# A change to a kernel

A Trainium2 kernel in raw Bass. Each change is traced through the code before it is run; then its result is given, and at the end why.

## The inputs

The reference program's inputs, by name, type and shape:

~~~text
x: float32 [4, 1024, 256]
ctx_768: float32 [4, 77, 192]
mask_BxS2_bf1: bool [4, 77]
L0_xattn_Wq: float32 [256, 256]
L0_xattn_bq: float32 [256]
L0_xattn_Wk: float32 [192, 256]
L0_xattn_bk: float32 [256]
L0_xattn_Wv: float32 [192, 256]
L0_xattn_bv: float32 [256]
L0_xattn_Wo: float32 [256, 256]
L0_xattn_bo: float32 [256]
L0_ffn_w_gate: float32 [768, 256]
L0_ffn_w_up: float32 [768, 256]
L0_ffn_w_down: float32 [256, 768]
L1_xattn_g_norm: float32 [256]
L1_xattn_null_kv: float32 [2, 64]
L1_xattn_Wq: float32 [256, 1024]
L1_xattn_Wkv: float32 [192, 2048]
L1_xattn_Wout: float32 [1024, 256]
L1_xattn_g_out: float32 [256]
L1_ffn_W: float32 [8, 256, 256]
L1_ffn_b: float32 [8, 256]
L1_ffn_Wg: float32 [8, 256]
L1_ffn_bg: float32 [8]
~~~

## The kernel

This version passes the check below. Parts that the changes do not touch are left out, as marked.

~~~python
from contextlib import ExitStack
import concourse.bass as bass
from concourse import mybir
from concourse.alu_op_type import AluOpType as ALU
F32 = mybir.dt.float32
F32R = mybir.dt.float32r
I16 = mybir.dt.int16
U16 = mybir.dt.uint16
U8 = mybir.dt.uint8
ACT = mybir.ActivationFunctionType
AX = mybir.AxisListType
RMAX = bass.bass_isa.ReduceOp.max
P = 128
B, SEQ, D = 4, 1024, 256
NKEY, CD = 77, 192
H = 16
NT = B * SEQ // P
TPB = SEQ // P
KT = D // P
# ... lines 20 to 31 left out
NE = 8
# ... lines 33 to 38 left out
class At:
    def __init__(self, t0, i=None):
        self.t0, self.i = t0, i
    def __add__(self, k):
        return At(self.t0 + k, self.i)
    def of(self, f):
        if self.i is None:
            return f(self.t0)
        return self.i * (f(self.t0 + 2) - f(self.t0)) + f(self.t0)
    @property
    def n(self):
        return self.t0 if self.i is None else self.i * 2 + self.t0
    @property
    def batch(self):
        return self.n // TPB
    @property
    def p(self):
        return self.t0 % 2
    def ok(self):
        return 0 <= self.t0 < NT
# ... lines 59 to 66 left out
class Slots:
    def __init__(self, order, place):
        self.banks, self.last, held = {}, {}, {}
# ... lines 70 to 73 left out
    def bank(self, kind, t, k=0):
        return self.banks[kind, t.t0, k]
    def before(self, kind, t, k=0):
        last = self.last[kind, t.t0, k]
# ... lines 78 to 97 left out
def _program(nc, stack, x, ctx_kv, mask, w, out):
    sem = Sems(nc)
    def sbuf(st, name, shape, dt=F32):
        return st.enter_context(nc.sbuf_tensor(name, shape, dt))
    xs = sbuf(stack, "xs", [P, NT * D])
    ident = sbuf(stack, "ident", [P, P])
# ... lines 104 to 112 left out
    s_vw, s_go = stack.enter_context(nc.semaphore("vw")), stack.enter_context(nc.semaphore("gout"))
    nneg = sbuf(stack, "nneg", [P, B])
    vscr = nc.dram_tensor("vw_scratch", (H, KP, B * D), F32, kind="Internal").ap()
# ... lines 116 to 119 left out
    ffnw = FfnWeights(nc, until_ffn, att0, sem, sbuf, ident)
    fw = dict(wTh=ffnw.wTh, wTl=ffnw.wTl, dTh=ffnw.dTh, dTl=ffnw.dTl)
    pr = Prepare0(att0, sem, sbuf, w, ctx_kv, cscr, mscr, nneg, s_id, ident, mhalf)
# ... lines 123 to 126 left out
    fold, down = ffn(nc, sem, old, sbuf, xs, dict(fw, ident=ident, hmean=hmean, hrstd=hrstd, hamax=hamax, w=w, cscr=cscr, vscr=vscr, kscr=kscr, mscr=mscr,
# ... lines 128 to 130 left out
    mw = MoeWeights(nc, sem, fold, w, ident)
    att = attention1(nc, sem, down, xt, dict(ident=ident, mhalf=mhalf, nneg=nneg, s_vw=s_vw, s_go=s_go, vscr=vscr,
                                             fold=fold, mw=mw))
    experts = moe(nc, sem, att, xs, xt, col, dict(w, ident=ident, mhalf=mhalf, mw=mw), out)
    finish(nc, down, att, experts)
class Stage:
    def __init__(self, sync, tensor, scalar, gpsimd, vector, **sems):
        self.sync, self.tensor, self.scalar, self.gpsimd, self.vector = sync, tensor, scalar, gpsimd, vector
        self.sems = sems
def steps(program, n=None):
    if n is None:
        for _ in program:
            pass
    else:
        for _ in range(n):
            next(program)
def finish(nc, down, att, experts):
    with nc.Block() as block:
        @block.sync
        def _(sp):
            down.sync(sp)
            att.sync(sp)
            experts.sync(sp)
        @block.tensor
        def _(pe):
            d, a, m = down.tensor(pe), att.tensor(pe), experts.tensor(pe)
# ... lines 157 to 159 left out
            steps(a, 1)
            steps(d, 1)
            steps(a, 1)
# ... lines 163 to 169 stand in the diff
        @block.scalar
        def _(act):
            d, a, m = down.scalar(act), att.scalar(act), experts.scalar(act)
            steps(d)
            steps(a, 5 + NT - 2)
# ... lines 175 to 180 left out
        def _(pool):
            a, m = att.gpsimd(pool), experts.gpsimd(pool)
            steps(a, 5 + NT - 3)
# ... lines 184 to 214 left out
class Prepare0:
    def __init__(self, st, sem, sbuf, w, ctx_kv, cscr, mscr, nneg, s_id, ident, mhalf):
        self.w, self.ctx_kv, self.cscr, self.s_id, self.ident, self.mhalf = w, ctx_kv, cscr, s_id, ident, mhalf
# ... lines 218 to 270 left out
    def masks(self, dve, part):
        mb, nm, nneg, s_nv = self.mb, self.nm, self.nneg, self.s_nv
        if part == 1:
            dve.tensor_scalar(nm[:], mb[:], -1.0, 1.0, ALU.mult, ALU.add).then_inc(s_nv, 1)
            dve.tensor_reduce(nneg[:], mb[:, :, 0:NKEY], AX.X, ALU.add).then_inc(s_nv, 1)
# ... lines 276 to 291 left out
    def selectors(self, pool):
        s_id, hsel2, psel = self.s_id, self.hsel2[:].rearrange("p r h -> p (r h)"), self.psel
        pool.memset(self.ident[:], 0.0).then_inc(s_id, 1)
# ... lines 295 to 395 left out
class FoldedKeys:
# ... lines 397 to 400 left out
        self.raw = self.place("k_raw", [P, KT, SW])
# ... lines 402 to 408 left out
        self.high, self.low = [high0, high1], [low0, low1]
# ... lines 410 to 431 left out
    def high_half(self, act, k):
        act.wait_ge(self.s_kr, 32)
        act.copy(self.high[0][:, k, :], self.raw[:, k, :]).then_inc(self.s_kh, 1)
# ... lines 435 to 456 left out
        self.w, self.cscr, self.kscr, self.vscr, self.mscr, self.ident = w, cscr, kscr, vscr, mscr, ident
# ... lines 458 to 465 left out
        self.nc, part = nc, KT * FI * 4
# ... lines 467 to 482 left out
        self.s_gs, self.s_T, self.s_Te = s("p_gs"), s("p_T"), s("p_Te")
# ... lines 484 to 539 left out
        last = pe.transpose(self.query_bank(m, k), self.wq[m // 2 % 2][:, k, m % 2 * P:(m % 2 + 1) * P],
                            self.ident[:])
# ... lines 542 to 629 left out
def attention0(nc, sem, sbuf, xt, col, c):
# ... lines 631 to 636 left out
    s_xT, s_xTe, s_q, s_qe, s_S = s("xT"), s("xTe"), s("q"), s("qe"), s("S")
    s_xin = [s(f"xin{b}") for b in range(B)]
    s_mx, s_clip, s_sh, s_P = s("mx"), s("clip"), s("sh"), s("P")
    s_PT, s_PTe, s_PV, s_rec, s_O = s("PT"), s("PTe"), s("PV"), s("rec"), s("O")
    s_oT, s_oTe, s_y, s_xb, s_x1 = s("oT"), s("oTe"), s("y"), s("xb"), s("x1")
    s_st2, s_ag2, s_ve2, s_rs2, s_h, s_am = s("st2"), s("ag2"), s("ve2"), s("rs2"), s("h"), s("am")
# ... lines 643 to 653 left out
    with ExitStack() as st:
        ps = [st.enter_context(nc.psum_tensor(f"a0_ps{i}", [P, 512], F32)) for i in range(8)]
        S, R, X, PV, M = ps[0:2], ps[2:5], ps[5], ps[6], ps[7]
# ... lines 657 to 674 left out
        with nc.Block() as block:
# ... lines 676 to 691 left out
            def _(pe):
# ... lines 693 to 709 left out
                def body(t):
# ... lines 711 to 739 left out
                    if old.ok():
                        pe.wait_ge(s_O, old.of(lambda n: n + 1))
                        if not t.ok():
                            pe.wait_ge(s_PTe, 3 * NT)
# ... lines 744 to 747 left out
                    if t.t0 == NT - 2:
                        pe.wait_ge(s_clip, 4 * NT)
# ... lines 750 to 753 left out
                    if new.ok():
                        pe.wait_ge(s_xTe, new.of(lambda n: n + 1))
                        if new.t0 == 0:
                            pe.wait_ge(pr.s_wq, 16)
                        if new.t0 >= 5:
                            pe.wait_ge(s_x1, new.of(lambda n: n - 4))
# ... lines 760 to 768 left out
                    if old.ok():
# ... lines 770 to 774 left out
                        else:
                            pe.wait_ge(s_x1, old.of(lambda n: n))
# ... lines 777 to 779 left out
                        last.then_inc(s_y, 1)
                    if t.ok():
                        if t.t0 >= 1:
                            pe.wait_ge(s_O, t.of(lambda n: n))
                        for k, js in enumerate(PTS):
                            pe.wait_ge(s_PTe, t.of(lambda n: 3 * n + k + 1))
# ... lines 786 to 799 left out
            def _(act):
                def body(t):
                    new, old, nxt = t + 3, t + -1, t + 2
                    def probs(k):
                        js = PTS[k]
                        act.wait_ge(s_PT, t.of(lambda n: 3 * n + k + 1))
                        act.copy(PTs[t.p][:, js[0]:js[-1] + 1, :].rearrange("p j n -> p (j n)"),
                                 R[k][:, 0:len(js) * P]).then_inc(s_PTe, 1)
# ... lines 808 to 812 left out
                    if new.ok():
# ... lines 814 to 818 left out
                        act.copy(xnT[new.p][:].rearrange("p k n -> p (k n)"), X[:, 0:D]).then_inc(s_xTe, 1)
# ... lines 820 to 825 left out
                    if old.ok():
                        if old.t0 >= 2:
                            act.wait_ge(s_y, old.of(lambda n: n - 1))
                        act.copy(oT[old.p][:].rearrange("p k n -> p (k n)"), R[2][:, D:2 * D]).then_inc(s_oTe, 1)
                    if new.ok():
                        act.wait_ge(s_q, new.of(lambda n: n + 1))
                        if new.t0 >= 2:
                            act.wait_ge(s_S, new.of(lambda n: 4 * (n - 1)))
# ... lines 834 to 880 left out
            def _(dve):
                def body(t):
                    a = t + 2
                    if a.ok():
                        if a.t0 >= 2:
                            dve.wait_ge(s_PT, a.of(lambda n: 3 * (n - 1)))
                        def clip(g):
                            dve.wait_ge(s_S, a.of(lambda n: 4 * n + g + 1))
                            dve.tensor_scalar(U[a.p][:, g * QW:(g + 1) * QW], S[sb[g]][:, 0:QW], CLAMP, -CLAMP, ALU.min,
                                              ALU.max).then_inc(s_clip, 1)
                        def neg_top(g):
                            dve.wait_ge(s_clip, a.of(lambda n: 4 * n + g + 1))
                            dve.tensor_reduce(mx[a.p][:, 4 * g:4 * g + 4],
                                              U[a.p][:, g * QW:(g + 1) * QW].rearrange("p (h k) -> p h k", k=KP),
                                              AX.X, ALU.max, negate=True).then_inc(s_mx, 1)
# ... lines 896 to 906 left out
                    if old.ok():
                        dve.wait_ge(s_y, old.of(lambda n: n + 1))
                        dve.wait_ge(s_xb, old.of(lambda n: n + 1))
                        dve.tensor_tensor(xt(old), M[:, 0:D], xt(old), ALU.add).then_inc(s_x1, 1)
                    if b.ok():
# ... lines 912 to 914 left out
                        if old.ok():
                            dve.wait_ge(s_x1, old.of(lambda n: n + 1))
                        dve.tensor_scalar(xn[b.p][:], xt(b), xag[:, b.p, 0:1], xrs[:, b.p:b.p + 1],
                                          ALU.subtract, ALU.mult).then_inc(s_xn, 1)
                    if old.ok():
                        if not b.ok():
                            dve.wait_ge(s_x1, old.of(lambda n: n + 1))
                        dve.bn_stats(st2[:, old.p, :], xt(old)).then_inc(s_st2, 1)
                    if new.ok():
                        if new.t0 % TPB == 0:
                            dve.wait_ge(s_xin[new.t0 // TPB], 16)
# ... lines 926 to 948 left out
                    if old.ok():
# ... lines 950 to 952 left out
                        dve.tensor_scalar(hb[:, old.p, :], xt(old), yag[:, old.p, 0:1], None,
                                          ALU.subtract).then_inc(s_h, 1)
                        dve.tensor_copy(col(c["hmean"], old), yag[:, old.p, 0:1])
                        dve.wait_ge(s_h, old.of(lambda n: n + 1))
# ... lines 957 to 967 left out
                for t in range(FIRST + 2, LAST + 1):
                    if t in VALUES:
                        pr.finish_values(dve, VB[VALUES[t]], VALUES[t])
                    body(At(t))
                    if t in QUANT:
                        fw.quantise(dve, *QUANT[t])
                    if t == NT - 3:
# ... lines 975 to 982 left out
                dve.wait_ge(s_am, NT)
                dve.wait_ge(s_rs2, NT)
                dve.tensor_tensor(c["hamax"][:], c["hamax"][:], c["hrstd"][:], ALU.mult)
    return S
def attention1(nc, sem, down, xt, c):
# ... lines 988 to 991 left out
    s_xT, s_xTe, s_xl, s_S, s_mx, s_E = s("xT"), s("xTe"), s("xl"), s("S"), s("mx"), s("E")
    s_sm, s_den, s_rec, s_N, s_PT, s_PTe = s("sm"), s("den"), s("rec"), s("N"), s("PT"), s("PTe")
    s_y, s_y2, s_st2, s_ag2, s_ve2, s_rs2 = s("y"), s("y2"), s("st2"), s("ag2"), s("ve2"), s("rs2")
    s_h, s_yg, s_x1 = s("h"), s("yg"), s("x1")
# ... lines 996 to 1002 stand in the diff
    FIRST, LAST = -5, NT + 1
    with ExitStack() as st:
        ps = [st.enter_context(nc.psum_tensor(f"a1_ps{i}", [P, 512], F32)) for i in range(8)]
        S, X, R, Y = ps[0:3], ps[3], ps[4:7], ps[7]
# ... lines 1007 to 1020 left out
        rc = [place(f"a1_rc{i}", [P, H]) for i in range(2)]
        st2 = place("a1_st2", [P, 2, 6])
        yag = place("a1_yag", [P, 2, 2])
# ... lines 1024 to 1031 stand in the diff
            return S[(4 * a.t0 + g) % 3]
        assert fold.at <= fold.limit
        def sync(sp):
            sp.wait_ge(fold.s_kl, KT)
# ... lines 1036 to 1038 left out
            for b in range(1, B):
                sp.wait_ge(s_vl, 4 * b)
                fold.load_raw(sp, b, s_kr)
                if b == 1:
                    sp.wait_ge(s_dn, NT)
                    mw.load_experts(sp)
                sp.wait_ge(s_kl, 4 * b)
                fold.load_values(sp, b)
                if b == 1:
                    mw.load_rows(sp)
        def tensor(pe):
            def scores(a, g):
                if 4 * a.t0 + g >= 3:
                    pe.wait_ge(s_E, 4 * a.t0 + g - 2)
                if a.t0 == 0 and g == 0:
                    pe.wait_ge(fold.s_kl, KT)
                if a.t0 % TPB == 0 and a.t0 >= TPB and g == 0:
                    pe.wait_ge(s_kl, 4 * a.batch)
                n = 0
                for x_, k_ in ((xnT, fold.high), (xnl, fold.high), (xnT, fold.low)):
                    for k in range(KT):
                        last = pe.matmul(
                            bank(a, g)[:, 0:QW], x_[a.p][:, k, :],
# ... lines 1062 to 1064 left out
                last.then_inc(s_S, 1)
            def probs_T(t, k):
                if k == 0:
                    pe.wait_ge(s_N, t.of(lambda n: n + 1))
                if k == 0 and t.t0 == 0:
# ... lines 1070 to 1075 stand in the diff
            def body(t):
                nxt, new = t + 2, t + 3
                if t.ok():
                    probs_T(t, 0)
                    probs_T(t, 1)
                if nxt.ok():
                    pe.wait_ge(s_xTe, nxt.of(lambda n: n + 1))
                    pe.wait_ge(s_xl, nxt.of(lambda n: n + 1))
# ... lines 1084 to 1093 stand in the diff
                    last.then_inc(s_xT, 1)
                if nxt.ok():
# ... lines 1096 to 1105 stand in the diff
                    if t.t0 >= 1:
                        pe.wait_ge(s_y2, t.of(lambda n: n))
                    vh, vl = fold.vhigh[t.batch % 2], fold.vlow[t.batch % 2]
                    n = 0
                    for p_, v_, ready in ((PTs, vh, s_PTe), (PTs, vl, None), (PTl, vh, s_PTl)):
                        for k, js in enumerate(PTS):
                            if ready is not None:
                                pe.wait_ge(ready, t.of(lambda n: 3 * n + k + 1))
                            for j in js:
                                last = pe.matmul(Y[:, 0:D], p_[t.p][:, j, :], v_[:, j, :],
# ... lines 1116 to 1123 stand in the diff
        def scalar(act):
            def probs(t, k):
                js = PTS[k]
                act.wait_ge(s_PT, t.of(lambda n: 3 * n + k + 1))
                act.copy(PTs[t.p][:, js[0]:js[-1] + 1, :].rearrange("p j n -> p (j n)"),
                         R[k][:, 0:len(js) * P]).then_inc(s_PTe, 1)
            def exps(a, g):
# ... lines 1131 to 1133 left out
                for h in range(4 * g, 4 * g + 4):
                    last = act.activation(U[a.p][:, h * KP:(h + 1) * KP],
                                          bank(a, g)[:, (h % 4) * KP:(h % 4 + 1) * KP], ACT.Exp,
                                          bias=mx[a.p][:, h:h + 1])
                last.then_inc(s_E, 1)
            def body(t):
                a, b, c_ = t + 2, t + 3, t + -1
                if t.ok():
                    if t.t0 >= 2:
# ... lines 1143 to 1148 stand in the diff
                    act.wait_ge(s_y, c_.of(lambda n: n + 1))
                    if c_.t0 >= 2:
                        act.wait_ge(s_x1, c_.of(lambda n: n - 1))
                    act.copy(yb[c_.p][:], Y[:, 0:D]).then_inc(s_y2, 1)
                if b.ok():
                    act.wait_ge(s_xT, b.of(lambda n: n + 1))
# ... lines 1155 to 1167 stand in the diff
                    if b == 1:
                        act.wait_ge(s_dn, NT)
                    if b >= 2:
                        act.wait_ge(s_S, 4 * TPB * (b - 1))
                fold.high_quarter(act, b, q).then_inc(s_kh, 1)
            def value_high(b, q):
                if q == 0:
                    act.wait_ge(s_vw, 16 * b + 16)
                    if b >= 2:
                        act.wait_ge(s_y, TPB * (b - 1))
                fold.value_high(act, b, q).then_inc(s_vh, 1)
            for t in range(FIRST, LAST + 1):
                body(At(t))
# ... lines 1181 to 1183 left out
                if t in SPLIT:
                    high(*SPLIT[t])
                if t in VSPLIT:
                    value_high(*VSPLIT[t])
                yield
        def gpsimd(pool):
# ... lines 1190 to 1193 left out
            def body(t):
# ... lines 1195 to 1206 left out
                if a.ok():
                    pool.wait_ge(s_h, a.of(lambda n: n + 1))
                    pool.tensor_tensor(yb[a.p][:], yb[a.p][:], fold.gout[:], ALU.mult).then_inc(s_yg, 1)
                    pool.wait_ge(s_yg, a.of(lambda n: n + 1))
                    pool.tensor_tensor(xt(a), xt(a), yb[a.p][:], ALU.add).then_inc(s_x1, 1)
            for t in range(FIRST, LAST + 1):
                if t == 1:
                    pool.wait_ge(s_dn, NT)
# ... lines 1215 to 1218 left out
        def vector(dve):
            def remainder(a):
                dve.wait_ge(s_xTe, a.of(lambda n: n + 1))
                if a.t0 >= 2:
                    dve.wait_ge(s_S, a.of(lambda n: 4 * (n - 1)))
                dve.tensor_tensor(xnl[a.p][:].rearrange("p k n -> p (k n)"), X[:, 0:D],
                                  xnT[a.p][:].rearrange("p k n -> p (k n)").bitcast(F32),
                                  ALU.subtract).then_inc(s_xl, 1)
            def sums(a):
                dve.wait_ge(s_E, a.of(lambda n: 4 * n + 4))
                dve.tensor_reduce(sm[a.p][:], heads(U[a.p])[:, :, 0:NKEY + 1], AX.X, ALU.add).then_inc(s_sm, 1)
# ... lines 1230 to 1235 left out
            def body(t):
                a = t + 2
                def top(g):
                    if a.ok():
                        if g == 0 and a.t0 >= 2:
                            dve.wait_ge(s_E, a.of(lambda n: 4 * n - 4))
                        dve.wait_ge(s_S, a.of(lambda n: 4 * n + g + 1))
                        dve.tensor_reduce(mx[a.p][:, 4 * g:4 * g + 4],
                                          bank(a, g)[:, 0:QW].rearrange("p (h k) -> p h k", k=KP),
                                          AX.X, ALU.max, negate=True).then_inc(s_mx, 1)
                def probs(k):
                    js = PTS[k]
                    if t.ok():
                        dve.wait_ge(s_PTe, t.of(lambda n: 3 * n + k + 1))
                        dve.tensor_tensor(PTl[t.p][:, js[0]:js[-1] + 1, :].rearrange("p j n -> p (j n)"),
                                          R[k][:, 0:len(js) * P],
                                          PTs[t.p][:, js[0]:js[-1] + 1, :].rearrange("p j n -> p (j n)").bitcast(F32),
                                          ALU.subtract).then_inc(s_PTl, 1)
# ... lines 1254 to 1256 left out
                top(1)
                if t.ok() and t.t0 >= 2:
                    dve.wait_ge(s_y, t.of(lambda n: n - 1))
# ... lines 1260 to 1269 stand in the diff
                    if b.t0 >= 2:
# ... lines 1271 to 1280 stand in the diff
                    dve.bn_stats(st2[:, old.p, :], yb[old.p][:]).then_inc(s_st2, 1)
                if new.ok():
                    dve.wait_ge(s_x2, new.t0 + 1)
# ... lines 1284 to 1288 left out
                if done.ok():
                    dve.wait_ge(s_rs2, done.of(lambda n: n + 1))
                    dve.tensor_scalar(yb[done.p][:], yb[done.p][:], yag[:, done.p, 0:1], yrs[:, done.p:done.p + 1],
                                      ALU.subtract, ALU.mult).then_inc(s_h, 1)
# ... lines 1293 to 1304 left out
            def low(b, q):
                dve.wait_ge(s_kh, 4 * (b - 1) + q + 1)
                fold.low_quarter(dve, b, q).then_inc(s_kl, 1)
            def value_low(b, q):
                dve.wait_ge(s_vh, 4 * b + q + 1)
                fold.value_low(dve, b, q).then_inc(s_vl, 1)
            for t in range(FIRST, LAST + 1):
                body(At(t))
                if t in (FIRST + 2, FIRST + 3):
                    for q in range(2):
                        value_low(0, 2 * (t - FIRST - 2) + q)
                if t in SPLIT:
                    low(*SPLIT[t])
# ... lines 1318 to 1324 stand in the diff
        self.wh = nc.alloc_sbuf_tensor_at("m_wh", [P, KT, EW + 2 * NE], F32R, offset=fold.base)
        self.wl = nc.alloc_sbuf_tensor_at("m_wl", [P, KT, EW], F32R, offset=fold.base + 2 * fold.size)
        assert KT * (EW + 2 * NE) * 4 <= 2 * fold.size
        at = fold.end
        self.raw = nc.alloc_sbuf_tensor_at("m_raw", [P, NE, 2, D], F32, offset=at)
        at += NE * 2 * D * 4
        self.rg = nc.alloc_sbuf_tensor_at("m_rg", [NE, D], F32, offset=at)
        self.braw = nc.alloc_sbuf_tensor_at("m_braw", [96, D], F32, offset=at + D * 4)
        self.be = nc.alloc_sbuf_tensor_at("m_be", [96, D], F32R, offset=at + 2 * D * 4)
        self.bg = nc.alloc_sbuf_tensor_at("m_bg", [P, NE], F32, offset=at + 3 * D * 4)
        self.end = at + 3 * D * 4 + NE * 4
        self.base, self.EW, self.w, self.ident = fold.base, EW, w, ident
        self.s_in = [sem(f"mw_in{i}") for i in range(3)]
        self.s_c, self.s_T, self.s_h, self.s_l = sem("mw_c"), sem("mw_T"), sem("mw_h"), sem("mw_l")
        self.s_z, self.s_b = sem("mw_z"), sem("mw_b")
    def load_experts(self, sp):
        w = self.w
        for h in range(2):
            sp.dma_start(self.raw[:, 4 * h:4 * h + 4].rearrange("p e m d -> p (e m) d"),
                         w["L1_ffn_W"][4 * h:4 * h + 4].rearrange("e (m p) d -> p (e m) d", p=P)
                         ).then_inc(self.s_in[h], 16)
    def load_rows(self, sp):
        w = self.w
        sp.dma_start(self.rg[:], w["L1_ffn_Wg"]).then_inc(self.s_in[2], 16)
        sp.wait_ge(self.s_z, 1)
# ... lines 1350 to 1361 stand in the diff
        act.wait_ge(self.s_c, 64)
        act.copy(self.be[:], self.braw[:]).then_inc(self.s_b, 1)
    def bias_low(self, dve):
# ... lines 1365 to 1389 stand in the diff
        self.at = nc.sbuf_base
        self.wTh = sbuf(keep, "wTh", [P, 2, KT, FI], F32R)
        self.wTl = sbuf(keep, "wTl", [P, 2, KT, FI], F32R)
        self.dTh = sbuf(keep, "dTh", [P, FI // P, D], F32R)
        self.dTl = sbuf(keep, "dTl", [P, FI // P, D], F32R)
        self.ident = ident
        self.HB = FI // 32
        self.raw = [sbuf(temp, f"f_raw{i}", [P, 2 * FI]) for i in range(3)]
# ... lines 1398 to 1403 left out
    def load(self, sp, w):
        for i, n in enumerate(("L0_ffn_w_up", "L0_ffn_w_gate", "L0_ffn_w_down")):
            sp.dma_start(self.raw[i][:].rearrange("p (m n) -> p m n", n=w[n].shape[1]),
# ... lines 1407 to 1427 left out
    def to_float(self, act, i, h):
        act.wait_ge(self.s_q, 2 * i + h + 1)
        act.copy(self.raw[i][:, h * FI:(h + 1) * FI], self.wq[i][:, h * FI:(h + 1) * FI]).then_inc(self.s_f, 1)
# ... lines 1431 to 1440 left out
    def part(self, n, high):
        n, h = n // 2, n % 2
        i, m = n // 3, 2 * (n % 3)
        if i < 2:
            return (self.wTh if high else self.wTl)[:, i, h, m * P:(m + 2) * P]
        return (self.dTh if high else self.dTl)[:, m + h, :]
    def transpose(self, pe, bank, n):
        pe.wait_ge(self.s_wd, 2 * (n // 6) + 2)
        for j, src in enumerate(self.blocks(n)):
            last = pe.transpose(bank[:, D + j * P:D + (j + 1) * P], src, self.ident[:])
        last.then_inc(self.s_wT, 1)
    def high(self, act, bank, n):
        act.copy(self.part(n, True), bank[:, D:2 * D]).then_inc(self.s_wh, 1)
# ... lines 1454 to 1457 left out
def ffn(nc, sem, retired, sbuf, xs, c):
# ... lines 1459 to 1473 left out
    s_hs, s_b = [s("hs0"), s("hs1")], [s("b0"), s("b1")]
# ... lines 1475 to 1481 left out
    with ExitStack() as st:
# ... lines 1483 to 1490 left out
        ps = [st.enter_context(nc.psum_tensor(f"f_ps{i}", [P, 512], F32)) for i in range(8)]
        T, R, Y = ps[0:2], ps[2:6], ps[4:8]
# ... lines 1493 to 1538 left out
        def load_h(sp, t):
            for i, h_ in enumerate((bh, bl)):
                sp.wait_ge(s_hs[t.p], t.of(lambda n: 32 * (n // 2 + 1)))
                sp.dma_start(h_[t.p][:].rearrange("p k n -> p (k n)").bitcast(F32),
                             hscr[bass.ds(t.n * 2 + i, 1)].rearrange("u p n -> p (u n)")
                             ).then_inc(s_b[t.p], 16)
# ... lines 1545 to 1585 left out
        with nc.Block() as block:
# ... lines 1587 to 1600 left out
            def _(dve):
# ... lines 1602 to 1608 left out
                dve.tensor_reduce(loc[:, 0:1], c["hamax"][:], AX.X, ALU.max).then_inc(s_loc, 1)
# ... lines 1610 to 1645 left out
                dve.tensor_reduce(loc[:, 1:2], amt[:], AX.X, ALU.max).then_inc(s_loc, 1)
# ... lines 1647 to 1708 left out
        with nc.Block() as block:
# ... lines 1710 to 1888 left out
            def _(dve):
# ... lines 1890 to 1905 left out
                dve.tensor_reduce(loc[:, 2:3], amu[:], AX.X, ALU.max).then_inc(s_loc, 1)
                dve.wait_ge(s_am2, NU)
                dve.tensor_reduce(loc[:, 3:4], am2[:], AX.X, ALU.max).then_inc(s_loc, 1)
# ... lines 1909 to 1937 left out
                dve.tensor_reduce(loc[:, 4:5], am3[:], AX.X, ALU.max).then_inc(s_loc, 1)
# ... lines 1939 to 1974 left out
        def scalar(act):
            def body(t):
                for k in range(UC):
# ... lines 1978 to 1981 left out
                    if t.t0 == 0 and k == 0:
                        act.activation(q[:, 0:CW], G[:, 0:CW], ACT.Copy, scale=kpr).then_inc(s_half[0], 1)
                        act.wait_ge(s_half[0], 1)
                        act.copy(oh[0][:, 0, 0:CW], q[:, 0:CW]).then_inc(s_half[1], 1)
# ... lines 1986 to 1990 left out
                    act.copy(oh[t.p][:, k, cols], q[:, cols]).then_inc(s_oh, 1)
# ... lines 1992 to 1998 left out
        def tensor(pe):
# ... lines 2000 to 2017 left out
            for u in range(1, UC):
                ready(0, u)
                for j in range(TC):
                    last = down(0, j, u, (0, 1))
                    if u == UC - 1:
                        last.then_inc(s_dn, 1)
                        yield
            for t in range(1, NCH):
                for j in range(TC):
# ... lines 2027 to 2032 left out
                    yield
    return fold, Stage(sync, tensor, scalar, None, vector, s_oq=s_oq, s_dn=s_dn, s_x2=s_x2)
def moe(nc, sem, att, xs, xt, col, c, out):
    def s(name):
        return sem("m_" + name)
    NB = NE // 2
    EW = NE * D
# ... lines 2040 to 2042 left out
    s_xT, s_xh, s_xl, s_lg, s_E = s("xT"), s("xh"), s("xl"), s("lg"), s("E")
    s_l, s_top, s_idx, s_fi, s_sel, s_sh, s_ex = s("l"), s("top"), s("idx"), s("fi"), s("sel"), s("sh"), s("ex")
    s_l0, s_gp = s("l0"), s("gp")
    s_r, s_g, s_gT, s_gTe, s_bias, s_acc = s("r"), s("g"), s("gT"), s("gTe"), s("bias"), s("acc")
    s_out, s_m1, s_sc, s_h1, s_half, s_done = s("out"), s("m1"), s("sc"), s("h1"), s("half"), s("done")
    with ExitStack() as st:
# ... lines 2049 to 2055 stand in the diff
            size = 2 if dt == U16 else 4
            for n in shape[1:]:
                size *= n
            at[0] += -(-size // 32) * 32
            return t
        iota = place("m_iota", [P, NE])
# ... lines 2062 to 2068 left out
        lg = [place(f"m_lg{i}", [P, NE]) for i in range(2)]
        ls = [place(f"m_ls{i}", [P, NE]) for i in range(2)]
        ex = [place(f"m_ex{i}", [P, NE]) for i in range(2)]
        m1 = [place(f"m_max{i}", [P, 1]) for i in range(2)]
        top = [place(f"m_top{i}", [P, NE]) for i in range(2)]
        idx = [place(f"m_idx{i}", [P, NE], U16) for i in range(2)]
        fi = [place(f"m_fi{i}", [P, 2]) for i in range(2)]
        sel = [place(f"m_sel{i}", [P, 2, NE]) for i in range(2)]
        es = [place(f"m_es{i}", [P, 1]) for i in range(2)]
        rs = [place(f"m_rs{i}", [P, 1]) for i in range(2)]
        g = [place(f"m_g{i}", [P, NE]) for i in range(2)]
        gp = [place(f"m_gp{i}", [P, 3, 32], F32R) for i in range(2)]
        gT = [place(f"m_gT{i}", [96, P], F32R) for i in range(2)]
# ... lines 2082 to 2088 stand in the diff
                for k in range(KT):
                    last = pe.matmul(o_, x_[a.p][:, k, :], w_[:, k, cols], start=(n == 0), stop=(n == 3 * KT - 1))
                    n += 1
            return last
        def tensor(pe):
            def experts(t, q):
                if t.t0 >= 1 and q < 2:
                    pe.wait_ge(s_acc, t.of(lambda n: NA * (n - 1) + 2 * q + 2))
                elif t.t0 >= 1:
# ... lines 2098 to 2113 stand in the diff
                    for x_, n in ((xh, 2 * NE), (xl, NE)):
                        for k in range(KT):
                            last = pe.matmul(GL[:, 0:n], x_[a.p][:, k, :], wh[:, k, EW:EW + n],
                                             start=(n > NE and k == 0), stop=(n == NE and k == KT - 1),
# ... lines 2118 to 2124 stand in the diff
                    pe.transpose(GT[0:96, 0:P], gp[t.p][:].rearrange("p a n -> p (a n)").bitcast(F32),
                                 c["ident"][:]).then_inc(s_gT, 1)
                a = t + 2
                if a.ok():
                    pe.wait_ge(s_xn, a.of(lambda n: n + 1))
# ... lines 2130 to 2150 stand in the diff
                act.wait_ge(s_E, t.of(lambda n: NB * n + 3 + e // 2))
                act.activation(half[t.p][:, e, :], X[2 + e // 2][:, (e % 2) * D:(e % 2 + 1) * D], ACT.Copy,
                               scale=g[t.p][:, 4 + e:5 + e]).then_inc(s_sc, 1)
            def body(t):
# ... lines 2155 to 2158 left out
                if t.ok():
# ... lines 2160 to 2162 left out
                    act.copy(gT[t.p][:], GT[0:96, 0:P]).then_inc(s_gTe, 1)
# ... lines 2164 to 2168 left out
                if a.ok():
                    act.wait_ge(s_xT, a.of(lambda n: n + 1))
                    if a.t0 >= 2:
                        act.wait_ge(s_E, a.of(lambda n: NB * (n - 1)))
                    act.copy(xh[a.p][:].rearrange("p k n -> p (k n)"), T[:, 0:D]).then_inc(s_xh, 1)
# ... lines 2174 to 2202 left out
        def sync(sp):
# ... lines 2204 to 2210 left out
            sp.wait_ge(s_out, 16 * (NT // TO))
        def vector(dve):
            def body(t):
                def add(e):
                    if not t.ok():
                        return
                    dve.wait_ge(s_E, t.of(lambda n: NB * n + e // 2 + 1))
# ... lines 2218 to 2223 left out
                if a.ok():
                    one = a.of(lambda n: n + 1)
                    if a.t0 == 0:
                        dve.wait_ge(s_c, NE + 2)
                        dve.wait_ge(mw.s_c, 64)
                    dve.wait_ge(s_lg, one)
                    dve.tensor_tensor(lg[p][:], GL[:, 0:NE], bg[:], ALU.add).then_inc(s_l0, 1)
                add(1)
                if a.ok():
                    dve.wait_ge(s_l0, one)
                    dve.tensor_tensor(lg[p][:], GL[:, NE:2 * NE], lg[p][:], ALU.add).then_inc(s_l, 1)
                    dve.wait_ge(s_l, one)
                    dve.tensor_reduce(m1[p][:], lg[p][:], AX.X, ALU.max).then_inc(s_m1, 1)
# ... lines 2237 to 2274 left out
                if b.ok():
                    dve.wait_ge(s_xh, b.of(lambda n: n + 1))
                    if b.t0 >= 2:
                        dve.wait_ge(s_E, b.of(lambda n: NB * (n - 1)))
                    dve.tensor_tensor(xl[b.p][:].rearrange("p k n -> p (k n)"), T[:, 0:D],
                                      xh[b.p][:].rearrange("p k n -> p (k n)").bitcast(F32),
                                      ALU.subtract).then_inc(s_xl, 1)
                if t.ok():
                    dve.wait_ge(s_bias, t.of(lambda n: n + 1))
                    dve.wait_ge(s_acc, t.of(lambda n: NA * n + 4))
                    dve.tensor_tensor(xt(t), BO[:, 0:D], xt(t), ALU.add).then_inc(s_acc, 1)
                a, b = t + 4, t + 3
                if a.ok():
                    if a.t0 <= 4:
                        dve.wait_ge(s_x1, a.t0 + 1 if a.t0 < 4 else NT)
# ... lines 2290 to 2328 left out
~~~

## The check

Each version is built for the chip and then run in the instruction-level simulator with its race detector on. The run must end, and the outputs must be finite and agree with the reference within bounds. A version can fail by a data race, a semaphore race, a deadlock, NaN or inf, wrong values, a read of memory that it has not written, or a refusal by the build. The simulator fills memory that was never written with NaN and refuses most reads of bytes that still belong to an earlier tile.

## Change 1, to the kernel above

~~~diff
--- before.py
+++ after.py
@@ -163,7 +163,9 @@
             steps(d)
             steps(a, NT - 2)
             steps(m, 3)
-            steps(a, 2)
+            steps(a, 1)
+            steps(m, 1)
+            steps(a, 1)
             steps(m, 1)
             steps(a)
             steps(m)
@@ -996,7 +998,7 @@
     s_kr, s_kh, s_kl = s("kr"), s("kh"), s("kl")
     s_vh, s_vl, s_PTl = s("vh"), s("vl"), s("PTl")
     s_vw, mw, fold = c["s_vw"], c["mw"], c["fold"]
-    W_AT = {NT - 2: range(0, 6), NT - 1: range(6, 9)}
+    W0, NWT = NT - TPB, 6
     s_oq, s_dn, s_x2 = down.sems["s_oq"], down.sems["s_dn"], down.sems["s_x2"]
     SPLIT = {TPB * (b - 1) + q: (b, q) for b in range(1, B) for q in range(4)}
     VSPLIT = {TPB * (b - 1) + 4 + q: (b, q) for b in range(1, B) for q in range(4)}
@@ -1024,8 +1026,12 @@
         yve = place("a1_yve", [P, 2])
         yrs = place("a1_yrs", [P, 2])
         yb = [place(f"a1_yb{i}", [P, D]) for i in range(2)]
-        def weights_at(t):
-            return W_AT.get(t.t0, ())
+        def beside(t):
+            return t.t0 - W0 if 0 <= t.t0 - W0 < NWT else None
+        behind, spare = R[2][:, D:2 * D], X[:, D:2 * D]
+        rest = [(2 * NWT + i, S[i // 2][:, i % 2 * D:(i % 2 + 1) * D]) for i in range(2 * NE + 1 - 2 * NWT)]
+        def filled(n):
+            return min(n - n % 2 + 2, 2 * NE + 1)
         def heads(u):
             return u[:].rearrange("p (h k) -> p h k", k=KP)
         def bank(a, g):
@@ -1070,6 +1076,10 @@
                     pe.wait_ge(s_x2, NT)
                 if t.t0 >= 1:
                     pe.wait_ge(s_PTl, t.of(lambda n: 3 * (n - 1) + k + 1))
+                if k == 2 and W0 < t.t0 <= W0 + NWT:
+                    pe.wait_ge(mw.s_l, 2 * (t.t0 - W0) - 1)
+                if k == 2 and beside(t) is not None:
+                    mw.transpose(pe, behind, 2 * beside(t))
                 for n, j in enumerate(PTS[k]):
                     last = pe.transpose(R[k][:, n * P:(n + 1) * P], U[t.p][:, j * P:(j + 1) * P], c["ident"][:])
                 last.then_inc(s_PT, 1)
@@ -1084,10 +1094,21 @@
                     scores(nxt, 0)
                 if t.ok():
                     probs_T(t, 2)
+                if t.t0 == W0 + NWT:
+                    pe.wait_ge(s_E, 4 * NT)
+                    for n, bank_ in rest:
+                        mw.transpose(pe, bank_, n)
+                if W0 < t.t0 < W0 + NWT:
+                    pe.wait_ge(mw.s_l, 2 * (t.t0 - W0))
                 if new.ok():
                     pe.wait_ge(s_xn, new.of(lambda n: n + 1))
                     if new.t0 >= 1:
                         pe.wait_ge(s_xl, new.of(lambda n: n))
+                if beside(t) is not None:
+                    if not new.ok():
+                        pe.wait_ge(s_xl, NT)
+                    mw.transpose(pe, spare, 2 * beside(t) + 1)
+                if new.ok():
                     for k in range(KT):
                         last = pe.transpose(X[:, k * P:(k + 1) * P], xn[new.p][:, k * P:(k + 1) * P],
                                             c["ident"][:])
@@ -1096,10 +1117,6 @@
                     scores(nxt, 1)
                     scores(nxt, 2)
                     scores(nxt, 3)
-                for n in weights_at(t)[0:3]:
-                    if n == 0:
-                        pe.wait_ge(s_E, 4 * NT)
-                    mw.transpose(pe, S, n)
                 if t.ok():
                     if t.t0 % TPB == 0:
                         pe.wait_ge(s_vl, 4 * t.batch + 4)
@@ -1116,8 +1133,6 @@
                                                  start=(n == 0), stop=(n == 3 * NJ - 1))
                                 n += 1
                     last.then_inc(s_y, 1)
-                for n in weights_at(t)[3:6]:
-                    mw.transpose(pe, S, n)
             for t in range(FIRST, LAST + 1):
                 body(At(t))
                 yield
@@ -1143,6 +1158,16 @@
                         act.wait_ge(s_y, t.of(lambda n: n - 1))
                     for k in range(3):
                         probs(t, k)
+                if beside(t) is not None:
+                    if beside(t) == 0:
+                        act.wait_ge(s_vl, 4 * B)
+                        act.wait_ge(s_S, 4 * W0)
+                    mw.high(act, behind, 2 * beside(t))
+                if t.t0 == W0 + NWT:
+                    for n, bank_ in rest:
+                        act.wait_ge(mw.s_T, filled(n))
+                        mw.high(act, bank_, n)
+                    mw.bias_high(act)
                 if a.ok():
                     exps(a, 0)
                 if c_.ok():
@@ -1155,13 +1180,11 @@
                     if b.t0 >= 2:
                         act.wait_ge(s_S, b.of(lambda n: 4 * (n - 1)))
                     act.copy(xnT[b.p][:].rearrange("p k n -> p (k n)"), X[:, 0:D]).then_inc(s_xTe, 1)
+                if beside(t) is not None:
+                    mw.high(act, spare, 2 * beside(t) + 1)
                 if a.ok():
                     for g in range(1, 4):
                         exps(a, g)
-                for n in weights_at(t):
-                    mw.high(act, S, n)
-                    if n == 0:
-                        mw.bias_high(act)
             def high(b, q):
                 if q == 0:
                     act.wait_ge(s_kr, 32 * b)
@@ -1260,10 +1283,25 @@
                 probs(0)
                 top(2)
                 probs(1)
+                if beside(t) is not None:
+                    dve.wait_ge(mw.s_h, 2 * beside(t) + 1)
                 probs(2)
+                if beside(t) is not None:
+                    if beside(t) == 0:
+                        dve.wait_ge(s_y, W0)
+                    mw.low(dve, behind, 2 * beside(t))
+                if t.t0 == W0 + NWT:
+                    for n, bank_ in rest:
+                        dve.wait_ge(mw.s_h, filled(n))
+                        mw.low(dve, bank_, n)
+                    mw.bias_low(dve)
                 top(3)
+                if beside(t) is not None:
+                    dve.wait_ge(mw.s_h, 2 * beside(t) + 2)
                 if (t + 3).ok():
                     remainder(t + 3)
+                if beside(t) is not None:
+                    mw.low(dve, spare, 2 * beside(t) + 1)
                 b = t + 4
                 if b.ok():
                     dve.wait_ge(s_rstd, b.of(lambda n: n + 1))
@@ -1271,10 +1309,6 @@
                         dve.wait_ge(s_xT, b.of(lambda n: n - 1))
                     dve.tensor_scalar(xn[b.p][:], xt(b), xag[:, b.p, 0:1], xrs[:, b.p:b.p + 1],
                                       ALU.subtract, ALU.mult).then_inc(s_xn, 1)
-                for n in weights_at(t):
-                    mw.low(dve, S, n)
-                    if n == 0:
-                        mw.bias_low(dve)
                 old, new, done = t + -1, t + 5, t + -2
                 if old.ok():
                     dve.wait_ge(s_y2, old.of(lambda n: n + 1))
@@ -1318,7 +1352,7 @@
                 if t in VSPLIT:
                     value_low(*VSPLIT[t])
                 yield
-    return Stage(sync, tensor, scalar, gpsimd, vector, s_x1=s_x1, s_PTe=s_PTl, s_y2=s_y2, s_xTe=s_xTe, s_xl=s_xl)
+    return Stage(sync, tensor, scalar, gpsimd, vector, s_x1=s_x1, s_PTe=s_PTl, s_y2=s_y2, s_xTe=s_xTe, s_xl=s_xl, s_E=s_E)
 class MoeWeights:
     def __init__(self, nc, sem, fold, w, ident):
         EW = NE * D
@@ -1350,12 +1384,14 @@
         for r in (0, 32, 64):
             sp.dma_start(self.braw[r:r + NE, :], w["L1_ffn_b"]).then_inc(self.s_c, 16)
         sp.dma_start(self.bg[:], w["L1_ffn_bg"].partition_broadcast(P)).then_inc(self.s_c, 16)
-    def bank(self, banks, n):
-        return banks[n % 3][:].rearrange("p (k o) -> p k o", k=KT)[:, :, 0:D if n < NE else NE]
     def part(self, high, n):
-        if n < NE:
-            return (self.wh if high else self.wl)[:, :, n * D:(n + 1) * D]
+        if n < 2 * NE:
+            return (self.wh if high else self.wl)[:, n % KT, n // KT * D:(n // KT + 1) * D]
         return self.wh[:, :, self.EW:self.EW + NE] if high else self.wh[:, :, self.EW + NE:self.EW + 2 * NE]
+    def source(self, bank, n):
+        if n < 2 * NE:
+            return bank
+        return bank.rearrange("p (k o) -> p k o", k=KT)[:, :, 0:NE]
     def bias_rows(self, pool):
         pool.memset(self.braw[:], 0.0).then_inc(self.s_z, 1)
     def bias_high(self, act):
@@ -1365,25 +1401,23 @@
         dve.wait_ge(self.s_b, 1)
         dve.tensor_tensor(self.be[64:64 + NE, :], self.braw[64:64 + NE, :], self.be[64:64 + NE, :].bitcast(F32),
                           ALU.subtract).then_inc(self.s_b, 1)
-    def transpose(self, pe, banks, n):
-        pe.wait_ge(self.s_in[n // 4], 16)
-        if n >= 3:
-            pe.wait_ge(self.s_l, n - 2)
-        for k in range(KT):
-            if n < NE:
-                for m in range(2):
-                    last = pe.transpose(banks[n % 3][:, k * D + m * P:k * D + (m + 1) * P],
-                                        self.raw[:, n, m, k * P:(k + 1) * P], self.ident[:])
-            else:
-                last = pe.transpose(banks[n % 3][:, k * D:k * D + NE], self.rg[:, k * P:(k + 1) * P],
+    def transpose(self, pe, bank, n):
+        pe.wait_ge(self.s_in[n // NE], 16)
+        if n < 2 * NE:
+            for m in range(2):
+                last = pe.transpose(bank[:, m * P:(m + 1) * P],
+                                    self.raw[:, n // KT, m, n % KT * P:(n % KT + 1) * P], self.ident[:])
+        else:
+            for k in range(KT):
+                last = pe.transpose(bank[:, k * P:k * P + NE], self.rg[:, k * P:(k + 1) * P],
                                     self.ident[0:NE, 0:NE])
         last.then_inc(self.s_T, 1)
-    def high(self, act, banks, n):
+    def high(self, act, bank, n):
         act.wait_ge(self.s_T, n + 1)
-        act.copy(self.part(True, n), self.bank(banks, n)).then_inc(self.s_h, 1)
-    def low(self, dve, banks, n):
+        act.copy(self.part(True, n), self.source(bank, n)).then_inc(self.s_h, 1)
+    def low(self, dve, bank, n):
         dve.wait_ge(self.s_h, n + 1)
-        dve.tensor_tensor(self.part(False, n), self.bank(banks, n), self.part(True, n).bitcast(F32),
+        dve.tensor_tensor(self.part(False, n), self.source(bank, n), self.part(True, n).bitcast(F32),
                           ALU.subtract).then_inc(self.s_l, 1)
 class FfnWeights:
     def __init__(self, nc, keep, temp, sem, sbuf, ident):
@@ -2049,7 +2083,7 @@
         mw = c["mw"]
         wh, wl, be, bg = mw.wh, mw.wl, mw.be, mw.bg
         ps = [st.enter_context(nc.psum_tensor(f"m_ps{i}", [P, 512], F32)) for i in range(8)]
-        X, T, GL, GT, BO = ps[4:7] + ps[0:1], ps[3], ps[1], ps[2], ps[7]
+        X, T, GL, GT, BO = ps[0:3] + ps[4:5], ps[3], ps[5], ps[6], ps[7]
         at = [-(-mw.end // 32) * 32]
         def place(name, shape, dt=F32):
             t = nc.alloc_sbuf_tensor_at(name, shape, dt, offset=at[0])
@@ -2082,7 +2116,7 @@
         half = [place(f"m_half{i}", [P, 4, D]) for i in range(2)]
         FIRST, LAST, LO, HI = -4, NT, 4, 27
         assert at[0] <= mw.base
-        s_x1, s_PTe, s_y2, s_xTe, s_xl1 = (att.sems[n] for n in ("s_x1", "s_PTe", "s_y2", "s_xTe", "s_xl"))
+        s_x1, s_PTe, s_y2, s_xTe, s_xl1, s_E1 = (att.sems[n] for n in ("s_x1", "s_PTe", "s_y2", "s_xTe", "s_xl", "s_E"))
         def product(pe, a, o_, cols):
             n = 0
             for x_, w_ in ((xh, wh), (xl, wh), (xh, wl)):
@@ -2098,16 +2132,12 @@
                     pe.wait_ge(s_sc, t.of(lambda n: 4 * (n - 1) + 2 * q - 2))
                 product(pe, t, X[q][:], slice(q * 2 * D, (q + 1) * 2 * D)).then_inc(s_E, 1)
             def body(t):
-                if t.t0 == 0:
-                    pe.wait_ge(mw.s_b, 2)
-                    pe.wait_ge(s_PTe, 3 * NT)
-                    pe.wait_ge(s_y2, NT)
-                if t.ok():
+                if t.ok() and t.t0 != 0:
                     experts(t, 0)
                 a = t + 1
                 if a.ok():
                     if a.t0 == 0:
-                        pe.wait_ge(mw.s_l, NE + 1)
+                        pe.wait_ge(s_PTe, 3 * NT)
                     pe.wait_ge(s_xl, a.of(lambda n: n + 1))
                     if a.t0 >= 1:
                         pe.wait_ge(s_l, a.of(lambda n: n))
@@ -2118,7 +2148,8 @@
                                              skip_group_check=True)
                     last.then_inc(s_lg, 1)
                 if t.ok():
-                    experts(t, 1)
+                    if t.t0 != 0:
+                        experts(t, 1)
                     pe.wait_ge(s_gp, t.of(lambda n: 2 * n + 2))
                     if t.t0 >= 1:
                         pe.wait_ge(s_gTe, t.of(lambda n: n))
@@ -2130,21 +2161,33 @@
                     if a.t0 == 0:
                         pe.wait_ge(s_xTe, NT)
                         pe.wait_ge(s_xl1, NT)
+                        pe.wait_ge(mw.s_l, NE + NE // 2)
                     if a.t0 >= 1:
                         pe.wait_ge(s_xl, a.of(lambda n: n))
                     for k in range(KT):
                         last = pe.transpose(T[:, k * P:(k + 1) * P], xn[a.p][:, k * P:(k + 1) * P], c["ident"][:])
                     last.then_inc(s_xT, 1)
                 if t.ok():
-                    experts(t, 2)
+                    if t.t0 != 0:
+                        experts(t, 2)
                     experts(t, 3)
                     pe.wait_ge(s_gTe, t.of(lambda n: n + 1))
+                    if t.t0 == 0:
+                        pe.wait_ge(mw.s_b, 2)
+                        pe.wait_ge(s_y2, NT)
                     if t.t0 >= 1:
                         pe.wait_ge(s_acc, t.of(lambda n: NA * n))
                     pe.matmul(BO[:, 0:D], gT[t.p][:], be[:], start=True, stop=True).then_inc(s_bias, 1)
             for t in range(FIRST, LO):
                 body(At(t))
                 yield
+                if t == -2:
+                    pe.wait_ge(mw.s_l, 2 * NE + 1)
+                    pe.wait_ge(s_E1, 4 * NT)
+                    pe.wait_ge(s_xl, 1)
+                    for q in range(3):
+                        experts(At(0), q)
+                    yield
             pipeline(pe, body, LO, LAST, LO, HI)
         def scalar(act):
             def weigh(t, e):
~~~

### Trace

1. Hunks in order.
 - finish: PE runs one `a` step, one extra `m` step, one `a` step.
 - Constants: `W0 = NT - TPB` = 24, `NWT` = 6.
 - Helpers: `beside`, `behind` = R[2] cols 256:512 (bank 6), `spare` = X cols 256:512 (bank 3), `rest` on S (banks 0-2), `filled`.
 - PE `probs_T` and body: waits on `mw.s_l`, `s_E`, `s_xl`; transposes moved there; old blocks removed.
 - ACT body, DVE body: `mw.high`, `mw.low`, bias calls moved.
 - Stage exports `s_E`.
 - MoeWeights: units become half experts (17 units); `part`, `source`, `transpose` re-indexed.
 - moe: X = banks 0,1,2,4, GL = 5, GT = 6, BO = 7; waits moved; `experts(At(0), 0..2)` hoisted behind body(-2).

2. Indices. NT=32, NE=8, KT=2. For t=24..29, `beside` = 0..5, so behind takes n=0,2,..,10 and spare n=1,3,..,11. `rest` has 17-12 = 5 entries: 12,13 on S[0], 14,15 on S[1], 16 on S[2]'s first half. All 17 units appear once. `s_in[n // NE]`: n=0..7 are experts 0..3, the first load; 8..15 are experts 4..7, the second; 16 is the rows. `part` for n=5 is k=1, columns 512:768, matching raw expert 2 with k=1; m gives 128-column halves as before. For n=16 both `source` and `part` are [128,2,8], with column k*128 as the transpose writes it. The values agree with the old layout.

3. Bank 6: can ACT, DVE and PE meet there? At t=24 PE waits for `s_PTl` of t-1, transposes unit 0 into behind, then the R[2] block, and increments `s_PT`. ACT copies R[2], then does `mw.high` on behind. DVE's `probs(2)` reads R[2], possibly while ACT reads behind: `dve.wait_ge(mw.s_h, 2 * beside(t) + 1)` stands before `probs(2)`, so ACT has left. At t=25 PE waits `mw.s_l` >= 1, unit 0's low; at t=27, >= 5; at t=30, >= 11, unit 10. This bank is ordered. Only transposes write it, so no accumulation is disturbed.

4. Bank 3. At t=24 PE waits `s_xl` >= 27 (tile 26 read), writes spare unit 1, then tile 27's transpose with `s_xT`. ACT copies X, then high(1). DVE waits `s_h` >= 2, runs remainder(27), then low(1). At t=25 PE waits `mw.s_l` >= 2 first. At t=29 no new tile exists: `pe.wait_ge(s_xl, NT)` and `mw.s_l` >= 10 cover it. The next user is moe's T, guarded by `mw.s_l` >= NE + NE//2 = 12, which is unit 11. Same-bank reads by ACT and DVE are kept apart by `s_h`.

5. Banks 0-2 at t=30. `pe.wait_ge(s_E, 4 * NT)` = 128 puts every exps read behind; each exp uses the `mx` that top made from the same bank (the `s_mx` wait itself is in left-out lines). `filled` gives 14,14,16,16,17: ACT starts S[0] only at s_T 14, when PE has left that bank; DVE starts S[0] at s_h 14, when ACT has left it. S[1] and S[2] likewise. Then `experts(At(0), 0..2)` writes banks 0-2 after `mw.s_l` >= 17, which is DVE's last low.

6. Does a cycle arise within a trip? t=25: PE's behind needs low(0) from DVE body 24; spare needs low(1) of body 24. ACT's high(2) needs only `probs_T(25, 2)`. PE's `scores(nxt, 3)` needs exps(27,0), which ACT reaches after high(2). DVE waits top(1), top(2), then s_h 3, then top(3): those come from PE and ACT, and none of them needs a later instruction of DVE. s_h 4 needs ACT's spare copy, which needs s_y 25 from PE body 24 and s_T 4. No edge goes back. At t=24 the added `s_vl` 16 comes from DVE after body 23, `s_S` 96 from PE body 21, and `s_y` 24 from PE body 23; all earlier trips.

7. SBUF: wh and wl overlay the fold region and are now written from t=24, while batch 3 still uses high[1], low[1], vhigh[1], vlow[1]. ACT waits `s_vl` 16 (raw no longer read) and `s_S` 96 (batch 2 keys read); DVE adds `s_y` 24 (batch 2 values read). That fits an overlay of raw and the index-0 buffers only, but the layout (lines 397 to 400 and 402 to 408) is left out, so this stays unverified.

8. moe's moved banks and waits. Bank 5 (GL): body(-1) waits `s_PTe`, which is att's `s_PTl`, at 96, so R[0..2] are read; that also covers X[3] on bank 4 and GT on bank 6, used later by PE in order. BO on bank 7 waits `s_y2` NT and `mw.s_b` 2 just before its matmul. The removed `mw.s_l` NE+1 before lg is covered by the 17 waited in the extra step, which precedes body(-1) on PE. Body(0) skips q=0,1,2 under `t.t0 != 0`, so s_E still counts 4 per tile in order 0..3. Product reads wh, wl and xh, xl of tile 0, guarded by `s_l` 17 and `s_xl` 1; s_xl follows s_xh.

9. Generator steps. The third `m` step ends at the yield of body(-2). The fourth resumes at `if t == -2`, runs the experts and yields. The fifth runs body(-1). If five `a` steps precede (lines 157 to 159 are left out), NT-2 more reach t=29, so the inserted step lies between t=30 and t=31, and `s_l` 17 is made by DVE's body 30. Matches.

10. Can the new wait deadlock? PE now needs moe's `s_xl` >= 1 before att t=31. That needs ACT's xh(0) and DVE's xl(0) before their att body 31, which waits for PE's t=31. ACT runs `steps(a, 5 + NT - 2)`, through t=29, and breaks off there, presumably for `m`, as PE does; lines 175 to 180 and DVE's 184 to 214 are left out. Body(-2)'s `s_l` 12 needs DVE body 29: since ACT's xh(0) follows ACT body 29, whose last exp needs DVE body 29's top(3), DVE cannot stand at xl(0) before body 29. That half closes; the other half depends on hidden lines.

11. Operands: ACT and DVE read PSUM fp32 and write SBUF F32R as before; each transpose is at most 128 columns inside one bank; DVE takes one PSUM input. The Trainium skill's PSUM page asks that two engines never share a bank and quadrant at once; steps 3 to 5 and 8 meet that. `s_E` is exported under the name that moe unpacks.

12. Weighing. No printed line gives a fault. The riskiest new access is the mixed use of bank 6, closed by `dve.wait_ge(mw.s_h, 2 * beside(t) + 1)` before `probs(2)`. Residual risks are a deadlock over moe's early `s_xl` and an overlap in the fold region, both in unseen lines. The forecast is a pass.

Verdict before the run: it passes the check (chance of passing: 77 in 100).

### Result

The version passed the check. It also gave the right result on a Trainium2 chip.

## Why change 1 passed

A near version failed with a data race:

~~~text
PsumBankConflict: PSUM bank conflict (core 0): Activation READ(a1_ps0) and the earlier PE WRITE(a1_ps0) both use PSUM bank 0, partitions 0-31, and nothing orders them: the earlier instruction is PE instruction #4613 and engine Activation is only synchronized with PE instructions through #4611.
Prior Instruction I-11432 :  PE Matmult out=[dt.float32@a1_ps0_set+384:[[512, 128], [1, 128]]] in=[dt.float32@ident_set:[[128, 128], [1, 128]], dt.float32@m_raw_7947_set+3456:[[4096, 128], [1, 128]]] start_tensor_calc=True stop_tensor_calc=True is_transpose=True tile_size=(128, 128) tile_position=(0, 0)  update:S[mw_T]++1
[cut]
~~~

From that version to this one:

~~~diff
--- before.py
+++ after.py
@@ -1031,4 +1031,6 @@
         behind, spare = R[2][:, D:2 * D], X[:, D:2 * D]
         rest = [(2 * NWT + i, S[i // 2][:, i % 2 * D:(i % 2 + 1) * D]) for i in range(2 * NE + 1 - 2 * NWT)]
+        def filled(n):
+            return min(n - n % 2 + 2, 2 * NE + 1)
         def heads(u):
             return u[:].rearrange("p (h k) -> p h k", k=KP)
@@ -1164,4 +1166,5 @@
                 if t.t0 == W0 + NWT:
                     for n, bank_ in rest:
+                        act.wait_ge(mw.s_T, filled(n))
                         mw.high(act, bank_, n)
                     mw.bias_high(act)
@@ -1290,4 +1293,5 @@
                 if t.t0 == W0 + NWT:
                     for n, bank_ in rest:
+                        dve.wait_ge(mw.s_h, filled(n))
                         mw.low(dve, bank_, n)
                     mw.bias_low(dve)
~~~

The easiest place to break was the tail at `t.t0 == W0 + NWT`, trip 30, where `rest` packs two units into each of S[0] and S[1] (12 and 13, 14 and 15) and puts unit 16 alone on S[2]. PE transposes all five in a row, with no wait for a reader between the two units of a bank.

`mw.high` by itself waits only `self.s_T, n + 1`. For unit 12 that is 13, which is met while PE still writes unit 13 into the other half of the same bank.

The near version shows this. Its message names an Activation read of `a1_ps0` against a PE transpose write at `a1_ps0_set+384`, in the second half of S[0], which carries the `mw_T` increment. So the write is likely unit 13's last transpose, and the read unit 12's copy.

`act.wait_ge(mw.s_T, filled(n))` raises the waits to 14, 14, 16, 16, 17, so ACT enters a bank only after PE's last write there. `dve.wait_ge(mw.s_h, filled(n))` does the same between ACT's and DVE's reads; no printed run lacks that line alone.

The deciding rule is on the Trainium skill's PSUM page and in the message: two engines may not touch one bank and quadrant at once, even at disjoint columns.

The trace in hindsight. The forecast was right. Step 5 decided it: it recounts `filled` as 14, 14, 16, 16, 17 and ties each value to the bank that PE and then ACT have left. The near version's message bears out the PE and ACT half.

Step 12 ranks bank 6 as the riskiest access; the break shown by a run was in the S banks that step 5 had closed.

Steps 7, 9 and 10 rested on left-out lines: the fold layout, the first five `a` steps, and the hidden ACT and DVE interleaving. The pass settles these for the simulator: no race over the fold region and no deadlock on `s_xl`. The right result on the chip is consistent with that.

To carry over. When a change packs two separately signalled units into one PSUM bank and quadrant, with no wait for a reader between them, check that a reader on another engine waits for the last write to the whole bank, and a second reader for the first reader's last access, not only for its own unit.
